# Slot-reuse ordering in the kernel's own planner, and the DRAM scratch writes of the two block-transpose paths

A Trainium2 kernel in Tile, reviewed for correctness before it was run.

## The reference

~~~python
import numpy as np
import jax
import jax.numpy as jnp
def _softmax(x, axis=-1):
    return jax.nn.softmax(x, axis=axis)
def _gelu(x):
    return jax.nn.gelu(x, approximate=True)
def _silu(x):
    return jax.nn.silu(x)
def _sigmoid(x):
    return jax.nn.sigmoid(x)
def _layernorm(x, axis=-1, eps=1e-5):
    m = jnp.mean(x, axis=axis, keepdims=True)
    v = jnp.var(x, axis=axis, keepdims=True)
    return (x - m) / jnp.sqrt(v + eps)
def _scatter_add(tgt, idx, src, axis=0):
    return tgt.at[idx].add(src)
def _segment_sum(src, seg, n):
    return jax.ops.segment_sum(src, seg, n)
kernel_name = 'mk_adj_resnorm_d4_adj_512_bc7d25'
def setup_inputs(seed: int = 0):
    np.random.seed(seed)
    _w = jnp.asarray
    def _rec_inputs():
        import jax
        import jax.numpy as jnp
        _gk = jax.random.key(seed)
        x = -0.0002928 + 1 * jax.random.normal(jax.random.fold_in(_gk, 1), (128, 128, 512), jnp.float32)
        _a = jax.random.bernoulli(jax.random.fold_in(_gk, 2), 0.125, (128, 128, 128))
        _a = jnp.logical_or(_a, jnp.eye(128, dtype=bool))
        _af = _a.astype(jnp.float32)
        _af = _af * jax.random.uniform(jax.random.fold_in(_gk, 3), (128, 128, 128), jnp.float32, 0.05, 1)
        adj = _af
        return x, adj
    x, adj = _rec_inputs()
    def _L0_gnn_setup():
        import jax, jax.numpy as jnp
        import numpy as np
        N = 8192
        F = 512
        C = 512
        key = jax.random.key(seed)
        k1, k2, k3 = jax.random.split(key, 3)
        X = jax.random.normal(k1, (1, N, F), dtype=jnp.float32)
        A = jax.random.uniform(k2, (1, N, N), dtype=jnp.float32)
        kernel = jax.random.normal(k3, (F, C), dtype=jnp.float32) * (1.0 / np.sqrt(F))
        bias = jnp.zeros((C,), dtype=jnp.float32)
        return {'X': X, 'A': A, 'kernel': kernel, 'bias': bias}
    _L0_gnn_all = _L0_gnn_setup()
    _L0_gnn_in = {k: v for k, v in _L0_gnn_all.items() if k in ('kernel', 'bias', )}
    del _L0_gnn_all
    def _L1_gnn_setup():
        import jax, jax.numpy as jnp
        import numpy as np
        IN_DIM = 512
        ATT_DIM = 64
        B, N = (4, 4096)
        key = jax.random.key(seed)
        k1, k2, k3, k4 = jax.random.split(key, 4)
        x = jax.random.normal(k1, (B, N, IN_DIM), dtype=jnp.float32)
        adj_matrix = (jax.random.uniform(k2, (B, N, N)) < 0.05).astype(jnp.float32)
        W_qk = jax.random.normal(k3, (2 * ATT_DIM, IN_DIM), dtype=jnp.float32) / np.sqrt(IN_DIM)
        W_v = jax.random.normal(k4, (IN_DIM, IN_DIM), dtype=jnp.float32) / np.sqrt(IN_DIM)
        return {'x': x, 'adj_matrix': adj_matrix, 'W_qk': W_qk, 'W_v': W_v}
    _L1_gnn_all = _L1_gnn_setup()
    _L1_gnn_in = {k: v for k, v in _L1_gnn_all.items() if k in ('W_qk', 'W_v', )}
    del _L1_gnn_all
    def _L2_gnn_setup():
        import jax, jax.numpy as jnp
        import numpy as np
        EPS = 1e-06
        key = jax.random.key(seed)
        k1, k2, k3 = jax.random.split(key, 3)
        B, N, F, O = (8, 4096, 512, 512)
        x = jax.random.normal(k1, (B, N, F), dtype=jnp.float32)
        adj = jax.random.uniform(k2, (B, N, N), dtype=jnp.float32)
        W = jax.random.normal(k3, (O, 2 * F), dtype=jnp.float32) * (1.0 / np.sqrt(2 * F))
        return {'x': x, 'adj': adj, 'W': W}
    _L2_gnn_all = _L2_gnn_setup()
    _L2_gnn_in = {k: v for k, v in _L2_gnn_all.items() if k in ('W', )}
    del _L2_gnn_all
    def _L3_gnn_setup():
        import jax, jax.numpy as jnp
        import numpy as np
        B, N, F_IN, F_OUT = (8, 2048, 512, 512)
        key = jax.random.key(seed)
        k1, k2, k3, k4 = jax.random.split(key, 4)
        X = jax.random.normal(k1, (B, N, F_IN), dtype=jnp.float32)
        A = jax.random.uniform(k2, (B, N, N), dtype=jnp.float32)
        bound = 1.0 / np.sqrt(F_IN)
        W = jax.random.uniform(k3, (F_IN, F_OUT), dtype=jnp.float32, minval=-bound, maxval=bound)
        b = jax.random.uniform(k4, (F_OUT,), dtype=jnp.float32, minval=-bound, maxval=bound)
        return {'X': X, 'A': A, 'W': W, 'b': b}
    _L3_gnn_all = _L3_gnn_setup()
    _L3_gnn_in = {k: v for k, v in _L3_gnn_all.items() if k in ('W', 'b', )}
    del _L3_gnn_all
    return {
        "x": x,
        "adj": adj,
        "L0_gnn_kernel": _L0_gnn_in["kernel"],
        "L0_gnn_bias": _L0_gnn_in["bias"],
        "L1_gnn_W_qk": _L1_gnn_in["W_qk"],
        "L1_gnn_W_v": _L1_gnn_in["W_v"],
        "L2_gnn_W": _L2_gnn_in["W"],
        "L3_gnn_W": _L3_gnn_in["W"],
        "L3_gnn_b": _L3_gnn_in["b"],
    }
def reference(x, adj, L0_gnn_kernel, L0_gnn_bias, L1_gnn_W_qk, L1_gnn_W_v, L2_gnn_W, L3_gnn_W, L3_gnn_b):
    import jax
    import jax.numpy as jnp
    def _L0_gnn_ref(X, A, kernel, bias):
        import jax, jax.numpy as jnp
        import numpy as np
        N = 8192
        F = 512
        C = 512
        Ah = A + jnp.eye(A.shape[-1], dtype=A.dtype)[None, :, :]
        dh = jax.lax.rsqrt(jnp.sum(Ah, axis=-1))
        An = dh[:, :, None] * Ah * dh[:, None, :]
        out = jnp.einsum('bnm,bmf,fc->bnc', An, X, kernel) + bias
        return jax.nn.relu(out)
    def _L1_gnn_ref(x, adj_matrix, W_qk, W_v):
        import jax, jax.numpy as jnp
        import numpy as np
        IN_DIM = 512
        ATT_DIM = 64
        B, N = (4, 4096)
        qk = jnp.einsum('bnd,ed->bne', x, W_qk)
        q, k = jnp.split(qk, 2, axis=-1)
        v = jnp.einsum('bnd,ed->bne', x, W_v)
        inv_scale = 1.0 / ATT_DIM ** 0.5
        scores = jnp.einsum('bnd,bmd->bnm', q, k) * inv_scale
        w = jnp.sum(scores * adj_matrix, axis=-1, keepdims=True)
        w = jax.nn.softmax(w, axis=1)
        return w * v
    def _L2_gnn_ref(x, adj, W):
        import jax, jax.numpy as jnp
        import numpy as np
        EPS = 1e-06
        deg = jnp.sum(adj, axis=-1, keepdims=True)
        agg = jnp.einsum('bij,bjf->bif', adj, x) / jnp.maximum(deg, EPS)
        cat = jnp.concatenate([x, agg], axis=2)
        out = jnp.einsum('bnf,of->bno', cat, W)
        return jax.nn.relu(out)
    def _L3_gnn_ref(X, A, W, b):
        import jax, jax.numpy as jnp
        import numpy as np
        B, N, F_IN, F_OUT = (8, 2048, 512, 512)
        A_hat = A + jnp.eye(A.shape[-1], dtype=A.dtype)
        d_inv_sqrt = A_hat.sum(axis=-1) ** (-0.5)
        L = A_hat * d_inv_sqrt[:, :, None] * d_inv_sqrt[:, None, :]
        x = X @ W + b
        return jnp.einsum('bij,bjf->bif', L, x)
    x = _layernorm(x + _L0_gnn_ref(x, adj, L0_gnn_kernel, L0_gnn_bias), axis=-1)
    x = _layernorm(x + _L1_gnn_ref(x, adj, L1_gnn_W_qk, L1_gnn_W_v), axis=-1)
    x = _layernorm(x + _L2_gnn_ref(x, adj, L2_gnn_W), axis=-1)
    x = _layernorm(x + _L3_gnn_ref(x, adj, L3_gnn_W, L3_gnn_b), axis=-1)
    return x
~~~

## The kernel before

This version deadlocked:

~~~text
DeadlockException: Deadlock detected!
Tile ana_2_355 (needed by I-356, InstTensorTensor from kernel.py::207) is waiting for a slot of tag 'ana' of pool 'ap' (bufs=1); all of that tag's slots are held by ana_1_164.
If the tiles on a line above must be live at the same time, raise bufs= for their tag or give some of them another tag.
  line 657, in kernel: with tile.TileContext(nc) as tc:
~~~

~~~python
from contextlib import ExitStack, contextmanager
import numpy as np
import concourse.bass as bass
import concourse.tile as tile
from concourse import mybir
from concourse.masks import make_identity
from concourse._compat import with_exitstack
FP = mybir.dt.float32
AF = mybir.ActivationFunctionType
ALU = mybir.AluOpType
AX = mybir.AxisListType
P = 128
K = 32
Q = P // K
G = 4
F = 512
C = F // P
H = F // 2
ATT = 64
LN_EPS = 1e-5
DEG_EPS = 1e-6
B11, T1, B21, B22, T2, T3, T4 = range(7)
class Ref:
    def __init__(self, tile_, steps, idx, quads):
        self.tile, self.steps, self.idx, self.quads = tile_, steps, idx, quads
    def __getitem__(self, key):
        k = key if isinstance(key, tuple) else (key,)
        quads = self.quads
        if k[0] != slice(None):
            start, stop, _ = k[0].indices(P)
            quads = range(start // 32, (stop + 31) // 32)
        return Ref(self.tile, self.steps + (lambda v: v[key],), self.idx[k[1:]], quads)
    def rearrange(self, pattern, **sizes):
        left, right = (s.split()[1:] for s in pattern.replace("(", " ( ").replace(")", " ) ").split("->"))
        groups, names, inside = [], [], False
        for s in left:
            if s in "()":
                inside = s == "("
                if inside:
                    groups.append([])
            else:
                if not inside:
                    groups.append([])
                groups[-1].append(s)
        dims = {}
        for g, n in zip(groups, self.idx.shape):
            known = [sizes[s] for s in g if s in sizes]
            for s in g:
                dims[s] = sizes.get(s, n // int(np.prod(known, dtype=int)))
        names = [s for g in groups for s in g]
        order = [s for s in right if s not in "()"]
        idx = self.idx.reshape([dims[s] for s in names]).transpose([names.index(s) for s in order])
        shape, inside = [], False
        for s in right:
            if s == "(":
                inside, size = True, 1
            elif s == ")":
                inside = False
                shape.append(size)
            elif inside:
                size *= dims[s]
            else:
                shape.append(dims[s])
        return Ref(self.tile, self.steps + (lambda v: v.rearrange(pattern, **sizes),), idx.reshape(shape), self.quads)
    def to_broadcast(self, shape):
        return Ref(self.tile, self.steps + (lambda v: v.to_broadcast(shape),),
                   np.broadcast_to(self.idx, shape[1:]), self.quads)
    def real(self):
        v = self.tile.real()
        for s in self.steps:
            v = s(v)
        return v
    def blocks(self):
        return [(q, b) for b in np.unique(self.idx // 32).tolist() for q in self.quads]
class Whole(Ref):
    def __init__(self, tile_, steps=()):
        super().__init__(tile_, steps, np.zeros(1, dtype=int), range(1))
    def __getitem__(self, key):
        return Whole(self.tile, self.steps + (lambda v: v[key],))
    def rearrange(self, pattern, **sizes):
        return Whole(self.tile, self.steps + (lambda v: v.rearrange(pattern, **sizes),))
class Planned:
    def __init__(self, pool, shape, dtype, kw):
        self.args = pool, shape, dtype, kw
        self.value, self.ops, self.writer, self.readers = None, [], {}, {}
    def real(self):
        if self.value is None:
            pool, shape, dtype, kw = self.args
            self.value = pool.tile(shape, dtype, **kw)
        return self.value
class Op:
    def __init__(self, engine):
        self.engine, self.dur, self.lat, self.calls, self.preds, self.succs = engine, 0, 0, [], set(), []
        self.last, self.start, self.end = float("inf"), None, None
class Plan:
    ENGINES = ("tensor", "vector", "scalar", "gpsimd", "sync")
    HOP = 200
    def __init__(self, nc, est):
        self.nc, self.est, self.ops, self.tags, self.group, self.dram = nc, est, [], {}, None, None
        for e in self.ENGINES:
            setattr(self, e, Recorder(self, e))
    def tile(self, pool, shape, tag, name, bufs):
        t = Planned(pool, shape, FP, dict(tag=tag, name=name, bufs=bufs))
        self.tags.setdefault((id(pool), tag, bufs), []).append(t)
        if pool is self.dram:
            return Whole(t)
        return Ref(t, (), np.arange(int(np.prod(shape[1:]))).reshape(shape[1:]), range(P // 32))
    @contextmanager
    def unit(self):
        self.group = Op("tensor")
        yield
        self.close()
    def close(self):
        op, self.group = self.group, None
        self.ops.append(op)
    def record(self, engine, method, args, kw):
        op = self.group if self.group is not None and engine == "tensor" else Op(engine)
        op.calls.append((method, args, kw))
        dur, op.lat = self.est(engine, method, args, kw)
        op.dur += dur
        out = kw.get("out", args[0] if args else None)
        outs = [v for v in (out, kw.get("accum_out")) if isinstance(v, Ref)]
        ins = [v for k, v in list(enumerate(args)) + list(kw.items())
               if isinstance(v, Ref) and v is not out and k != "accum_out"]
        for v in ins:
            self.touch(op, v, False)
        for v in outs:
            self.touch(op, v, True)
        op.preds.discard(op)
        if op is not self.group:
            self.ops.append(op)
    def touch(self, op, ref, write):
        t = ref.tile
        if not t.ops or t.ops[-1] is not op:
            t.ops.append(op)
        for b in ref.blocks():
            w = t.writer.get(b)
            if w is not None:
                op.preds.add(w)
            if write:
                op.preds.update(t.readers.pop(b, ()))
                t.writer[b] = op
            else:
                t.readers.setdefault(b, set()).add(op)
    def schedule(self):
        number = {op: i for i, op in enumerate(self.ops)}
        for (_, tag, bufs), tiles in self.tags.items():
            used = []
            for t in sorted((t for t in tiles if t.ops), key=lambda t: number[t.ops[0]]):
                if len(used) == bufs:
                    old = used.pop(min(range(bufs), key=lambda i: number[used[i].ops[-1]]))
                    assert number[old.ops[-1]] < number[t.ops[0]], (tag, bufs)
                    t.ops[0].preds.update(old.ops)
                used.append(t)
        now = 0
        for op in self.ops:
            assert all(number[p] < number[op] for p in op.preds)
            for p in op.preds:
                p.succs.append(op)
            if op.engine == "tensor":
                op.last = now
                now += op.dur
        for op in reversed(self.ops):
            due = min([s.last - self.hop(op, s) for s in op.succs], default=now)
            op.last = min(op.last, due - op.dur)
        queue = {e: [] for e in self.ENGINES}
        waiting = {op: len(op.preds) for op in self.ops}
        free = dict.fromkeys(self.ENGINES, 0)
        pe = [op for op in self.ops if op.engine == "tensor"]
        for op in self.ops:
            if not op.preds:
                queue[op.engine].append((0, number[op], op))
        done = []
        while len(done) < len(self.ops):
            best = None
            for e in self.ENGINES:
                q = queue[e]
                if e == "tensor":
                    q = [c for c in q if c[2] is pe[0]]
                if not q:
                    continue
                at = max(free[e], min(c[0] for c in q))
                pick = min((c for c in q if c[0] <= at), key=lambda c: (c[2].last, c[1]))
                for c in q:
                    if at < c[0] < at + pick[2].dur and c[2].last < at + pick[2].dur and c[2].last < pick[2].last:
                        pick, at = c, c[0]
                if best is None or at < best[0]:
                    best = at, e, pick
            at, e, pick = best
            queue[e].remove(pick)
            op = pick[2]
            op.start, op.end = at, at + op.dur
            free[e] = op.end
            if e == "tensor":
                pe.pop(0)
            done.append(op)
            for s in op.succs:
                waiting[s] -= 1
                if not waiting[s]:
                    queue[s.engine].append((max(p.end + self.hop(p, s) for p in s.preds), number[s], s))
        return done
    def hop(self, p, s):
        return p.lat if p.engine == s.engine and p.engine != "sync" else p.lat + self.HOP
    def emit(self):
        for op in self.schedule():
            for method, args, kw in op.calls:
                getattr(getattr(self.nc, op.engine), method)(
                    *[v.real() if isinstance(v, Ref) else v for v in args],
                    **{k: v.real() if isinstance(v, Ref) else v for k, v in kw.items()})
class Recorder:
    def __init__(self, plan, engine):
        self.plan, self.engine = plan, engine
    def __getattr__(self, method):
        return lambda *args, **kw: self.plan.record(self.engine, method, args, kw)
class Pool:
    def __init__(self, plan, pool, bufs):
        self.plan, self.pool, self.bufs = plan, pool, bufs
    def tile(self, shape, dtype, tag, name, bufs=None):
        return self.plan.tile(self.pool, shape, tag, name, bufs or self.bufs)
def estimate(engine, method, args, kw):
    out = args[0]
    n = out.idx.size if isinstance(out, Ref) else 0
    if engine == "tensor":
        return (max(109, 0.85 * n) if method == "transpose" else 2 * max(100, 0.833 * n + 2.5)), 100
    if method == "dma_start":
        size = max(int(np.prod(v.shape)) if isinstance(v, bass.AP) else v.idx.size * 32 * len(v.quads) for v in args)
        return max(450, 4 * size / 190) if engine == "sync" else 450, 2500
    if engine == "scalar":
        return (380 if method == "activation" else 160) + 0.83 * n, 0
    if engine == "gpsimd":
        if ALU.pow in args:
            return 400 + 150 * n, 0
        return 200 + 2.09 * n, 0
    if method in ("bn_stats", "tensor_reduce"):
        n = args[1].idx.size
    return 160 + 1.04 * n, 0
@with_exitstack
def kernel_body(
    ctx: ExitStack,
    tc: tile.TileContext,
    x: bass.AP,
    adj: bass.AP,
    w0: bass.AP,
    b0: bass.AP,
    wqkT: bass.AP,
    wvT: bass.AP,
    w2T: bass.AP,
    w3: bass.AP,
    b3: bass.AP,
    out: bass.AP,
):
    nc = Plan(tc.nc, estimate)
    B = x.shape[0]
    NT = B // G
    const = Pool(nc, ctx.enter_context(tc.tile_pool(name="const", bufs=1)), 1)
    xp = Pool(nc, ctx.enter_context(tc.tile_pool(name="xp", bufs=3)), 3)
    ap = Pool(nc, ctx.enter_context(tc.tile_pool(name="ap", bufs=2)), 2)
    tp = Pool(nc, ctx.enter_context(tc.tile_pool(name="tp", bufs=4)), 4)
    sp = Pool(nc, ctx.enter_context(tc.tile_pool(name="sp", bufs=4)), 4)
    ps_b = Pool(nc, ctx.enter_context(tc.tile_pool(name="ps_b", bufs=5, space=bass.MemoryType.PSUM)), 5)
    nc.dram = ctx.enter_context(tc.tile_pool(name="scratch", bufs=2, space=bass.MemoryType.DRAM))
    scratch = Pool(nc, nc.dram, 2)
    ps_t = Pool(nc, ctx.enter_context(tc.tile_pool(name="ps_t", bufs=3, space=bass.MemoryType.PSUM)), 3)
    ctx.enter_context(tc.manual_schedule())
    st = {}
    def load(t):
        a = ap.tile([P, G, P], FP, tag="adj", name=f"adj_{t}", bufs=2)
        nc.sync.dma_start(a, adj[t * G:(t + 1) * G].rearrange("g n m -> n g m"))
        xi = xp.tile([P, G, F], FP, tag="x", name=f"x_{t}")
        nc.sync.dma_start(xi, x[t * G:(t + 1) * G].rearrange("g n f -> n g f"))
        st["adj", t], st["x", t] = a, xi
    load(0)
    def weight(src, name, queue, turned=False):
        w = const.tile([P, 7, 2, H], FP, tag=name, name=name)
        for h in range(2):
            for j in range(2):
                s = src[:, j * H:(j + 1) * H]
                if turned:
                    s = s.rearrange("(b h c k) m -> h b k c m", b=Q, h=2, c=2)[h]
                    for b in range(Q):
                        queue.dma_start(w[b * K:(b + 1) * K, 2 * h + j], s[b])
                else:
                    queue.dma_start(w[:, 2 * h + j], s.rearrange("(h c p) m -> h p c m", h=2, c=2)[h])
        return w
    def weight_sums(w, eng):
        eng.tensor_tensor(w[:, T3], w[:, B22], w[:, T1], ALU.subtract)
        eng.tensor_tensor(w[:, T1], w[:, T1], w[:, B11], ALU.subtract)
        eng.tensor_tensor(w[:, T2], w[:, B22], w[:, T1], ALU.subtract)
        eng.tensor_tensor(w[:, T4], w[:, B21], w[:, T2], ALU.subtract)
    def broadcast_row(src, name, queue):
        r = const.tile([P, F], FP, tag=name, name=name)
        queue.dma_start(r, bass.AP(tensor=src.tensor, offset=src.offset, ap=[[0, P], [1, F]]))
        return r
    ident = const.tile([P, P], FP, tag="ident", name="ident")
    make_identity(tc.nc, ident.real())
    nhalf = const.tile([P, G], FP, tag="nhalf", name="nhalf")
    nc.vector.memset(nhalf, -0.5)
    w0_sb = weight(w0, "w0_sb", nc.scalar)
    b0_sb = broadcast_row(b0, "b0_sb", nc.scalar)
    wqk_sb = const.tile([P, C, 2 * ATT], FP, tag="wqk_sb", name="wqk_sb")
    nc.sync.dma_start(wqk_sb, wqkT.rearrange("(c p) m -> p c m", p=P))
    wv_sb = weight(wvT, "wv_sb", nc.sync)
    load(1)
    w2x_sb = weight(w2T[0:F, :], "w2x_sb", nc.sync, turned=True)
    w2a_sb = weight(w2T[F:2 * F, :], "w2a_sb", nc.sync)
    w3_sb = weight(w3, "w3_sb", nc.sync)
    b3_sb = broadcast_row(b3, "b3_sb", nc.sync)
    def per_graph(v):
        return v[:, :, None].to_broadcast([P, G, P])
    def prep_rows(t):
        a = st["adj", t]
        deg = sp.tile([P, G], FP, tag="deg", name=f"deg_{t}")
        nc.vector.tensor_reduce(deg, a, AX.X, ALU.add)
        dh = sp.tile([P, G], FP, tag="dh", name=f"dh_{t}")
        nc.vector.tensor_scalar(dh, deg, 1.0, None, ALU.add)
        d = sp.tile([P, G], FP, tag="d", name=f"d_{t}")
        nc.gpsimd.tensor_tensor(d, dh, nhalf, ALU.pow)
        dm = sp.tile([P, G], FP, tag="dm", name=f"dm_{t}")
        nc.vector.tensor_scalar(dm, deg, DEG_EPS, None, ALU.max)
        rdeg = sp.tile([P, G], FP, tag="rdeg", name=f"rdeg_{t}")
        nc.vector.reciprocal(rdeg, dm)
        ana = ap.tile([P, 2, G, P], FP, tag="ana", name=f"ana_{t}", bufs=1)
        nc.vector.tensor_tensor(ana[:, 0], a, ident[:, None, :].to_broadcast([P, G, P]), ALU.add)
        nc.vector.tensor_tensor(ana[:, 0], ana[:, 0], per_graph(d), ALU.mult)
        nc.vector.tensor_tensor(ana[:, 1], a, per_graph(rdeg), ALU.mult)
        st["ana", t], st["d", t], st["dm", t] = ana, d, dm
    def prep_tiles(t):
        st["anT", t] = ap.tile([P, G, P], FP, tag="anT", name=f"anT_{t}", bufs=3)
        st["arT", t] = ap.tile([P, G, P], FP, tag="arT", name=f"arT_{t}", bufs=2)
        return st["anT", t], st["arT", t], st.pop(("ana", t)), st["d", t]
    def prep_transpose(t):
        anT, arT, ana, d = prep_tiles(t)
        for i, done in ((0, lambda p: nc.vector.tensor_tensor(anT, p, per_graph(d), ALU.mult)),
                        (1, lambda p: nc.scalar.copy(arT, p))):
            p = ps_t.tile([P, G, P], FP, tag="pt", name=f"p_a{i}_{t}")
            with nc.unit():
                for g in range(G):
                    nc.tensor.transpose(p[:, g, :], ana[:, i, g, :], ident)
            done(p)
    def prep_turn(t):
        anT, arT, ana, d = prep_tiles(t)
        s = scratch.tile([Q, P, 2 * G, K], FP, tag="sa", name=f"sa_{t}")
        nc.sync.dma_start(s.rearrange("b n e j -> n e b j"), ana.rearrange("p k g (b j) -> p (k g) b j", b=Q))
        y = ap.tile([P, Q, 2 * G, K], FP, tag="ya", name=f"ya_{t}", bufs=1)
        for b in range(Q):
            nc.sync.dma_start(y[b * K:(b + 1) * K], s[b].rearrange("(a i) e j -> i a e j", i=K))
        nc.vector.transpose(anT.rearrange("p g (a i) -> p a g i", a=Q), y[:, :, 0:G, :])
        nc.vector.tensor_tensor(anT, anT, per_graph(d), ALU.mult)
        nc.vector.transpose(arT.rearrange("p g (a i) -> p a g i", a=Q), y[:, :, G:2 * G, :])
    def left(name, t):
        st[name, t] = tp.tile([P, G, C, P], FP, tag="left", name=f"{name}_{t}")
    def aggregate(name, t, g, aT):
        xin = st["x", t]
        p = ps_t.tile([P, C, P], FP, tag="pt", name=f"p_{name}_{t}_{g}")
        with nc.unit():
            for c in range(C):
                nc.tensor.matmul(p[:, c, :], xin[:, g, c * P:(c + 1) * P], aT[:, g, :], start=True, stop=True)
        nc.scalar.copy(st[name, t][:, g], p)
    def transpose_x(name, t, g):
        xin = st["x", t]
        p = ps_t.tile([P, C, P], FP, tag="pt", name=f"p_{name}_{t}_{g}")
        with nc.unit():
            for c in range(C):
                nc.tensor.transpose(p[:, c, :], xin[:, g, c * P:(c + 1) * P], ident)
        nc.scalar.copy(st[name, t][:, g], p)
    def turn_x(name, t, r):
        z = st["x", t].rearrange("p (q r) f -> p q r f", r=2)[:, :, r]
        s = scratch.tile([Q, P, 2, P], FP, tag="sx", name=f"{name}s_{t}_{r}")
        nc.sync.dma_start(s.rearrange("b n q f -> n q b f"), z.rearrange("p q (b f) -> p q b f", b=Q))
        y = tp.tile([P, Q, 2, P], FP, tag="y", name=f"{name}y_{t}_{r}", bufs=2)
        for b in range(Q):
            nc.sync.dma_start(y[b * K:(b + 1) * K], s[b].rearrange("(a i) q f -> i a q f", i=K))
        for q in range(2):
            nc.vector.transpose(st[name, t][:, 2 * q + r].rearrange("p c (a i) -> p a c i", a=Q),
                                y[:, :, q].rearrange("p a (c j) -> p a c j", c=C))
    def left_sums(name, t, eng=nc.gpsimd):
        a = st[name, t].rearrange("p (q r) (h c) n -> p q r h c n", r=2, h=2)
        a11, a12, a21, a22 = a[:, :, 0, 0], a[:, :, 0, 1], a[:, :, 1, 0], a[:, :, 1, 1]
        s1, s2, s3, s4 = (tp.tile([P, 2, 2, P], FP, tag=f"s{i}", name=f"{name}s{i}_{t}", bufs=3) for i in (1, 2, 3, 4))
        eng.tensor_tensor(s1, a21, a22, ALU.add)
        eng.tensor_tensor(s2, s1, a11, ALU.subtract)
        eng.tensor_tensor(s3, a11, a21, ALU.subtract)
        eng.tensor_tensor(s4, a12, s2, ALU.subtract)
        st[name, t] = {B11: a11, B21: a12, B22: s4, T4: a22, T1: s1, T2: s2, T3: s3}
    tails = []
    def finish_tails():
        while tails:
            tails.pop(0)()
    def project(name, t, parts, first, c11, fin, hooks=None, after=lambda: None, early=True):
        hooks = hooks or {}
        def region():
            return ps_b.tile([P, 2, H], FP, tag="pb", name=f"p_{name}_{t}")
        def product(p, k, fresh):
            with nc.unit():
                for q in range(2):
                    for i, (left_, w) in enumerate(parts):
                        for c in range(2):
                            nc.tensor.matmul(p[:, q, :], left_[k][:, q, c, :], w[:, k, c, :],
                                             start=(fresh and q == 0 and i == 0 and c == 0),
                                             stop=(i == len(parts) - 1 and c == 1), skip_group_check=True)
            for f in hooks.get(k, ()):
                f()
        def block(tag):
            return tp.tile([P, 2, H], FP, tag=tag, name=f"{tag}_{name}_{t}", bufs=1 if tag in ("u5", "sb") else 2)
        g, q, v = region(), None, None
        product(g, B11, True)
        sa, sb = first(g, block)
        finish_tails()
        if early:
            product(g, B21, False)
            c11(g, block)
        q = region()
        product(q, T1, True)
        u5 = block("u5")
        nc.vector.tensor_tensor(u5, q, sb, ALU.add)
        if not early:
            product(g, B21, False)
            c11(g, block)
        v = region()
        product(v, T2, True)
        u2 = block("u2")
        nc.vector.tensor_tensor(u2, v, sb, ALU.add)
        product(q, B22, False)
        nc.vector.tensor_tensor(u2, q, u2, ALU.add)
        fin(0, 1, u2)
        norm_stats(name, t, 0)
        product(v, T3, False)
        nc.vector.tensor_tensor(u5, v, u5, ALU.add)
        fin(1, 1, u5)
        def tail():
            product(v, T4, False)
            nc.vector.tensor_tensor(sa, v, sa, ALU.add)
            fin(1, 0, sa)
            norm_stats(name, t, 1)
            after()
        tails.append(tail)
    def half(z, r, h):
        return z.rearrange("p (q r) f -> p q r f", r=2)[:, :, r, h * H:(h + 1) * H]
    def copy_first(p, block):
        s = block("s")
        nc.scalar.copy(s, p)
        return s, s
    def norm_stats(name, t, r):
        z = st["x", t]
        mv = sp.tile([P, 2, 2], FP, tag="mv", name=f"mv{name}_{t}_{r}")
        for q in range(2):
            s = sp.tile([P, 6], FP, tag="bn", name=f"bn{name}_{t}_{r}_{q}")
            nc.vector.bn_stats(s, z[:, 2 * q + r, :])
            nc.vector.bn_aggr(mv[:, q, :], s)
        rstd = sp.tile([P, 2], FP, tag="rstd", name=f"rstd{name}_{t}_{r}")
        mr = sp.tile([P, 2], FP, tag="mr", name=f"mr{name}_{t}_{r}")
        nmr = sp.tile([P, 2], FP, tag="nmr", name=f"nmr{name}_{t}_{r}")
        nc.gpsimd.tensor_scalar(rstd, mv[:, :, 1], LN_EPS, None, ALU.add)
        nc.gpsimd.tensor_tensor(rstd, rstd, nhalf[:, 0:2], ALU.pow)
        nc.gpsimd.tensor_tensor(mr, mv[:, :, 0], rstd, ALU.mult)
        nc.scalar.mul(nmr, mr, -1.0)
        for q in range(2):
            zg = z[:, 2 * q + r, :]
            nc.scalar.activation(zg, zg, AF.Identity, bias=nmr[:, q:q + 1], scale=rstd[:, q:q + 1])
    def l0_agg(t, eng=nc.gpsimd):
        left("agg0", t)
        for g in range(G):
            aggregate("agg0", t, g, st["anT", t])
        left_sums("agg0", t, eng)
    def relu_add(t):
        def fin(r, h, blk):
            z = half(st["x", t], r, h)
            nc.vector.scalar_tensor_tensor(z, blk, 0.0, z, ALU.max, ALU.add)
        return fin
    def bias(h):
        return b0_sb[:, None, h * H:(h + 1) * H].to_broadcast([P, 2, H])
    def l0_out(t, hooks=None):
        fin = relu_add(t)
        def first(p, block):
            sa, sb = copy_first(p, block)[0], block("sb")
            nc.gpsimd.tensor_tensor(sb, sa, bias(1), ALU.add)
            nc.gpsimd.tensor_tensor(sa, sa, bias(0), ALU.add)
            return sa, sb
        def c11(p, block):
            c = block("u2")
            nc.vector.tensor_tensor(c, p, bias(0), ALU.add)
            fin(0, 0, c)
        project("o0", t, [(st.pop(("agg0", t)), w0_sb)], first, c11, fin, hooks)
    def l1_xT(t):
        left("xT1", t)
        for g in (0, 2, 1, 3):
            transpose_x("xT1", t, g)
    def l1_qk(t):
        xT = st.pop(("x1T", t))
        p = ps_t.tile([P, G, 2 * ATT], FP, tag="pt", name=f"p_qk_{t}")
        with nc.unit():
            for g in range(G):
                for c in range(C):
                    nc.tensor.matmul(p[:, g, :], xT[:, g, c, :], wqk_sb[:, c, :], start=(c == 0), stop=(c == C - 1))
        kd = tp.tile([P, G, ATT + 1], FP, tag="kd", name=f"kd_{t}", bufs=1)
        nc.scalar.copy(kd[:, :, 0:ATT], p[:, :, ATT:2 * ATT])
        nc.scalar.copy(kd[:, :, ATT], st["d", t])
        qs = tp.tile([P, G, ATT], FP, tag="qs", name=f"qs_{t}", bufs=1)
        nc.scalar.mul(qs, p[:, :, 0:ATT], 1.0 / ATT ** 0.5)
        st["qk", t] = qs, kd
    def l1_scores(t):
        qs, kd = st.pop(("qk", t))
        d, dm = st["d", t], st["dm", t]
        p = ps_t.tile([P, G, ATT + 1], FP, tag="pt", name=f"p_sc_{t}")
        with nc.unit():
            for g in range(G):
                nc.tensor.matmul(p[:, g, :], st["arT", t][:, g, :], kd[:, g, :], start=True, stop=True)
        w = sp.tile([P, G], FP, tag="w", name=f"w_{t}")
        scr = tp.tile([P, G, ATT], FP, tag="scr", name=f"scr_{t}", bufs=1)
        nc.vector.tensor_tensor(scr, p[:, :, 0:ATT], qs, ALU.mult)
        nc.vector.tensor_reduce(w, scr, AX.X, ALU.add)
        nc.vector.tensor_tensor(w, w, dm, ALU.mult)
        rs = sp.tile([P, G], FP, tag="rs", name=f"rs_{t}")
        nc.vector.tensor_tensor(rs, p[:, :, ATT], dm, ALU.mult)
        nc.vector.tensor_tensor(rs, rs, d, ALU.add)
        nc.vector.tensor_tensor(rs, rs, d, ALU.mult)
        st["w", t], st["rs", t] = w, rs
    def l1_softmax(t):
        p = ps_t.tile([P, P], FP, tag="pt", name=f"p_w_{t}")
        nc.tensor.transpose(p[:G, :], st.pop(("w", t)), ident)
        mx = sp.tile([G, 1], FP, tag="mx", name=f"mx_{t}")
        nc.vector.tensor_reduce(mx, p[:G, :], AX.X, ALU.max)
        nmx = sp.tile([G, 1], FP, tag="nmx", name=f"nmx_{t}")
        nc.vector.tensor_scalar(nmx, mx, -1.0, None, ALU.mult)
        e = sp.tile([G, P], FP, tag="e", name=f"e_{t}", bufs=2)
        ssum = sp.tile([G, 1], FP, tag="ssum", name=f"ssum_{t}")
        nc.scalar.activation(e, p[:G, :], AF.Exp, bias=nmx, scale=1.0, accum_out=ssum)
        rsum = sp.tile([G, 1], FP, tag="rsum", name=f"rsum_{t}")
        nc.vector.reciprocal(rsum, ssum)
        nc.vector.tensor_scalar(e, e, rsum, None, ALU.mult)
        st["e", t] = e
    def l1_weights(t):
        p = ps_t.tile([P, P], FP, tag="pt", name=f"p_ws_{t}")
        nc.tensor.transpose(p[:, :G], st.pop(("e", t)), ident[:G, :G])
        ws = sp.tile([P, G], FP, tag="ws", name=f"ws_{t}")
        nc.vector.tensor_copy(ws, p[:, :G])
        st["ws", t] = ws
    def l1_out(t, hooks=None):
        z = st["x", t]
        def fin(r, h, blk):
            for q in range(2):
                g = 2 * q + r
                zg = z[:, g, h * H:(h + 1) * H]
                nc.vector.scalar_tensor_tensor(zg, blk[:, q, :], st["ws", t][:, g:g + 1], zg, ALU.mult, ALU.add)
        project("v", t, [(st.pop(("xT1", t)), wv_sb)], copy_first, lambda p, b: fin(0, 0, p), fin, hooks,
                early=False)
    def l2_turn(t):
        left("xT2", t)
        for r in range(2):
            turn_x("xT2", t, r)
        left_sums("xT2", t)
    def l2_agg(t):
        left("agg2", t)
        for g in (0, 2, 1, 3):
            aggregate("agg2", t, g, st["arT", t])
        left_sums("agg2", t)
    def l2_out(t, hooks=None):
        fin = relu_add(t)
        project("o2", t, [(st.pop(("xT2", t)), w2x_sb), (st.pop(("agg2", t)), w2a_sb)],
                copy_first, lambda p, b: fin(0, 0, p), fin, hooks)
    def l3_agg(t):
        left("agg3", t)
        for g in (0, 2, 1, 3):
            aggregate("agg3", t, g, st["anT", t])
        left_sums("agg3", t)
    def l3_bias(t):
        z = st["x", t]
        for g in range(G):
            nc.vector.scalar_tensor_tensor(z[:, g, :], b3_sb, st["rs", t][:, g:g + 1], z[:, g, :],
                                           ALU.mult, ALU.add)
    def l3_out(t, hooks=None):
        def fin(r, h, blk):
            z = half(st["x", t], r, h)
            nc.vector.tensor_tensor(z, blk, z, ALU.add)
        project("o3", t, [(st.pop(("agg3", t)), w3_sb)], copy_first, lambda p, b: fin(0, 0, p), fin, hooks,
                after=lambda: store(t))
    def store(t):
        nc.sync.dma_start(out[t * G:(t + 1) * G].rearrange("g n f -> n g f"), st["x", t])
        for k in [k for k in st if k[1] == t]:
            del st[k]
    prep_rows(0)
    prep_transpose(0)
    weight_sums(w0_sb, nc.gpsimd)
    l0_agg(0, nc.vector)
    for t in range(NT + 1):
        a, b = t < NT, t >= 1
        more = t + 1 < NT
        u = t - 1
        def scores_in():
            l1_xT(t)
            st["x1T", t] = st["xT1", t]
            left_sums("xT1", t)
        if a:
            l0_out(t)
        if more:
            if b:
                load(t + 1)
            prep_rows(t + 1)
            if b:
                prep_turn(t + 1)
        if not b:
            weight_sums(wv_sb, nc.vector)
            for w in (w2x_sb, w2a_sb, w3_sb):
                weight_sums(w, nc.gpsimd)
        if a and b:
            l2_out(u, {T2: [scores_in], B22: [lambda: l1_qk(t)], T3: [lambda: l1_scores(t)],
                       T4: [lambda: l1_softmax(t)]})
        elif b:
            l2_out(u)
        else:
            finish_tails()
            scores_in()
            l1_qk(t)
            l1_scores(t)
            l1_softmax(t)
            prep_transpose(t + 1)
        if more:
            l0_agg(t + 1)
        finish_tails()
        if a:
            l1_out(t, {T1: [lambda: l1_weights(t)], T3: [lambda: l3_agg(u)] if b else []})
        elif b:
            l3_agg(u)
        if b:
            l3_bias(u)
            l3_out(u)
        else:
            finish_tails()
        if a:
            l2_turn(t)
            l2_agg(t)
    finish_tails()
    nc.emit()
def kernel(**inputs):
    import numpy as np
    import concourse.bacc as bacc
    from concourse.bass_utils import run_bass_kernel_spmd
    layouts = [
        ("x", lambda v: v),
        ("adj", lambda v: v),
        ("L0_gnn_kernel", lambda v: v),
        ("L0_gnn_bias", lambda v: v),
        ("L1_gnn_W_qk", lambda v: v.T),
        ("L1_gnn_W_v", lambda v: v.T),
        ("L2_gnn_W", lambda v: v.T),
        ("L3_gnn_W", lambda v: v),
        ("L3_gnn_b", lambda v: v),
    ]
    nc = bacc.Bacc("TRN2", target_bir_lowering=False, num_devices=1)
    arrays, args = {}, []
    for name, lay in layouts:
        a = np.ascontiguousarray(lay(np.asarray(inputs[name])))
        arrays[f"in_{name}_dram"] = a
        args.append(nc.dram_tensor(f"in_{name}_dram", a.shape, mybir.dt.from_np(a.dtype), kind="ExternalInput").ap())
    shape = inputs["x"].shape
    args.append(nc.dram_tensor("out_0_dram", shape, FP, kind="ExternalOutput").ap())
    with tile.TileContext(nc) as tc:
        kernel_body(tc, *args)
    r = run_bass_kernel_spmd(nc, [arrays], core_ids=[0])
    return r.results[0]["out_0_dram"]
~~~

## The change

Apart from `make_identity`, the kernel records every instruction in a plan, orders it with its own list scheduler and emits it under manual scheduling. The change makes every operation that can start a reused tile, not only the first recorded one, wait for all operations of the tile whose slot it takes. It also splits the scratch stores of `prep_turn` and `turn_x` into several DMAs of simpler shape. The data layout and the arithmetic stay the same.

~~~diff
--- before.py
+++ after.py
@@ -149,9 +149,11 @@
             for t in sorted((t for t in tiles if t.ops), key=lambda t: number[t.ops[0]]):
                 if len(used) == bufs:
                     old = used.pop(min(range(bufs), key=lambda i: number[used[i].ops[-1]]))
                     assert number[old.ops[-1]] < number[t.ops[0]], (tag, bufs)
-                    t.ops[0].preds.update(old.ops)
+                    for op in t.ops:
+                        if op.preds.isdisjoint(t.ops):
+                            op.preds.update(old.ops)
                 used.append(t)
         now = 0
         for op in self.ops:
             assert all(number[p] < number[op] for p in op.preds)
@@ -339,9 +341,10 @@
             done(p)
     def prep_turn(t):
         anT, arT, ana, d = prep_tiles(t)
         s = scratch.tile([Q, P, 2 * G, K], FP, tag="sa", name=f"sa_{t}")
-        nc.sync.dma_start(s.rearrange("b n e j -> n e b j"), ana.rearrange("p k g (b j) -> p (k g) b j", b=Q))
+        for b in range(Q):
+            nc.sync.dma_start(s[b], ana[:, :, :, b * K:(b + 1) * K].rearrange("p k g j -> p (k g) j"))
         y = ap.tile([P, Q, 2 * G, K], FP, tag="ya", name=f"ya_{t}", bufs=1)
         for b in range(Q):
             nc.sync.dma_start(y[b * K:(b + 1) * K], s[b].rearrange("(a i) e j -> i a e j", i=K))
         nc.vector.transpose(anT.rearrange("p g (a i) -> p a g i", a=Q), y[:, :, 0:G, :])
@@ -365,9 +368,10 @@
         nc.scalar.copy(st[name, t][:, g], p)
     def turn_x(name, t, r):
         z = st["x", t].rearrange("p (q r) f -> p q r f", r=2)[:, :, r]
         s = scratch.tile([Q, P, 2, P], FP, tag="sx", name=f"{name}s_{t}_{r}")
-        nc.sync.dma_start(s.rearrange("b n q f -> n q b f"), z.rearrange("p q (b f) -> p q b f", b=Q))
+        for q in range(2):
+            nc.sync.dma_start(s[:, :, q].rearrange("b n f -> n b f"), z[:, q].rearrange("p (b f) -> p b f", b=Q))
         y = tp.tile([P, Q, 2, P], FP, tag="y", name=f"{name}y_{t}_{r}", bufs=2)
         for b in range(Q):
             nc.sync.dma_start(y[b * K:(b + 1) * K], s[b].rearrange("(a i) q f -> i a q f", i=K))
         for q in range(2):
~~~

## The check

The check is the build for the chip, then a run in the instruction-level simulator with its race detector on. The run must end, and the outputs must be finite and agree with the reference within bounds. The ways it can end:

A. it passes
B. a data race: two accesses to the same memory (SBUF, PSUM or DRAM) that nothing orders, a PSUM bank conflict among them
C. a semaphore race: a wait that different increments can meet, or an increment or clear that is not ordered with a wait and can change what the wait sees
D. deadlock or hang: instructions wait on each other for ever, whether the build finds the cycle, the simulator stops, or the run times out
E. NaN or inf turns up in an output or on the way
F. wrong values: finite, but they differ from the reference by more than the check allows
G. a read of memory that was never written or still holds another tile's data, or an access out of bounds
H. the build refuses the kernel: no space, an operand or instruction that the hardware rules do not allow, or a check of the builder such as low-precision accumulation
I. the chip stops the program with an error

## The review, before the run

**Slot order (the earlier deadlock).** `prep_rows` writes `ana[:, 0]` and `ana[:, 1]` independently. The second needs only `a` and `rdeg`, so with edges on `t.ops[0]` alone it could be emitted ahead of the last reads of the previous `ana`.

The new loop adds `old.ops` to every op with `op.preds.isdisjoint(t.ops)`. Any other op of the tile has a predecessor inside the tile, and following predecessors back must end at such a root. So every op of `t` follows every op of `old`.

Each tag then splits into at most `bufs` chains with one live tile per chain, in emission order. At a tile's first write some slot's accessors have all been emitted, so slot waits only look backward. The same rule covers `ya` (four independent quadrant DMAs, bufs=1), `left` (one root per graph) and `y`.

**Can the planner stall?** `assert number[old.ops[-1]] < number[t.ops[0]]` means each new edge goes from a lower number to a higher one. PE order is also recording order, so the lowest unfinished op is always ready.

**Lifetimes.**
- `x` (bufs=3): `store(t-2)` is recorded in the tail that `l0_out(t)` runs, before `load(t+1)`.
- `anT` (3): the last use is `l3_agg(u)`, one iteration after `l2_agg`.
- `arT` (2): the last use is `l2_agg(t)`.
- `ana` (1): `prep_turn(t)` is recorded before `prep_rows(t+1)`.

**Scratch stores.**
- `s[b]` is [128, 8, 32]. The source `ana[..., b*K:(b+1)*K]` merges (k g) at stride 128 to the same shape, and four stores cover `sa`.
- In `turn_x`, `s[:, :, q]` as n b f is [128, 4, 128], the same as `z[:, q]`. Two stores cover `sx`, so nothing is read unwritten.
- The plan treats scratch as one block, so loads follow all stores. The framework supplies the real waits.

**Block transposes.** `y[b*32+i, a, e, j]` holds `ana[a*32+i, e, b*32+j]`. The Trainium skill's VectorE page says the engine transposes independent 32×32 blocks, so partition b*32+j receives node a*32+i, which is `anT[m, g, n]`.

For x, partition b*32+j and chunk c hold feature b*128+c*32+j. The turned `w2x` rows `(b h c k)` use b*128+(2h+c)*32+k, which matches.

**Seven-product algebra.** T1=B12−B11, T2=B22−T1, T3=B22−B12, and T4 is negated. C12=P1+P6+P5+P3, C22=P1+P5+P6+P7, and C21=P1+P6+P7 plus the negated product. All agree with `project`. `sb` carries bias half 1 and `sa` carries half 0.

**PSUM.** There are 5+3 one-bank tiles. Only the first matmul of a region has `start`. The Trainium skill's PSUM page says this clears the whole bank's bits, so the q=1 half overwrites first and later products accumulate. `l1_qk` starts each graph only after the previous group has closed.

**Phase order.** Tails run before their readers: l0's before `scores_in`, l2's before `l3_agg`, l1's before `l2_turn`. `l3_bias` follows `l3_agg`. `l1_weights` runs at T1, before the delayed `c11` with `early=False`. In-place operands count as writes, which still depend on the previous writer.

**Space, bytes per partition.** const 78368, xp 24576, ap 22528, tp about 80928, sp about 3200, in total about 209600. The SBUF page leaves about 208 KiB (212992). This is tight but fits, and the change adds no SBUF tile.

**Numerics.** Everything is fp32. The variance is biased, as in the reference. The softmax subtracts its maximum over nodes. `rs` = d(Σ A d + d) carries the L3 bias correctly.

**Least trust.** The earlier build stopped at the slot check, so nothing after it is proven here. The place to distrust is the pair of `nc.vector.transpose` calls on three-free-dimension views fed through DRAM scratch: their block order in the simulator, and the tracking of interleaved `s[:, :, q]` writes against `s[b]` reads. Flattened 32-column blocks give the right result, and conservative overlap tracking orders the accesses.

Chances: A 79%, B 4%, C 1%, D 6%, E 1%, F 4%, G 1%, H 3%, I 1%.
Forecast: A

## The result

The version passed the check.

## Why

**The slot order is what the earlier run decides.** The holder comes first in code order. With `t` = 0, `prep_rows(t + 1)` records `ana_1`, and `prep_transpose(t + 1)` records its last reads later in the same trip. The waiter, `ana_2`, is recorded by `prep_rows(t + 1)` with `t` = 1. Waiting for `ana_1` is therefore legal in code order.

The old planner put the reuse edges only on the first recorded op: `t.ops[0].preds.update(old.ops)`. For `ana` that op is the add into `ana[:, 0]`, and the multiply into `ana[:, 0]` depends on it. The multiply into `ana[:, 1]` reads only `a` and `per_graph(rdeg)`. It touches other 32-column blocks, so it had no edge to `ana_1`.

Its inputs are ready early. `adj_2` takes the slot of `adj_0`, which is last read in `prep_rows(0)`, while the transposes of `ana_1` wait their turn in the recorded PE order. The planner could emit the multiply first. Under `tc.manual_schedule()`, with `bufs=1`, a first write ahead of the holder's last read asks for a slot that only later instructions can free, and it holds up everything behind it on its engine; if that read depends on any of it, the build deadlocks. The message, "all of that tag's slots are held by ana_1_164", fits this. The line it gives, kernel.py::207, is the common call in `emit`, so the choice of op comes from the code and not from the message.

**Why the new edges are enough.** `if op.preds.isdisjoint(t.ops):` is true for every op of the tile that has no predecessor inside the tile. Predecessors have lower numbers, which `assert all(number[p] < number[op] for p in op.preds)` checks. Following them back inside the tile must end at such an op, and that op now waits for all of `old.ops`. No op of a reused tile can be emitted before the old tile is finished. This also covers `ya` and `y`, with four independent loads each, and `left`, with four independent graph writes.

The new edges cannot form a cycle, because `assert number[old.ops[-1]] < number[t.ops[0]]` makes them point forward.

**Scratch.** `for b in range(Q)` with `s[b]` covers all of `sa`, and `for q in range(2)` with `s[:, :, q]` covers all of `sx`. `Whole` gives a scratch tile a single block, so each store depends on the one before and every load on the last store. Leaving out one `b` or one `q` would make the loads read unwritten scratch (not run).

**Accumulation.** `start=(fresh and q == 0 and i == 0 and c == 0)` clears the bank's written bits, not its data, once per region. The q = 1 half overwrites first, and later products add. A `start` at q = 1 as well would clear the bits of the q = 0 columns, so the region's second product would overwrite there instead of adding (not run).

**Space.** The review's total of about 209600 bytes per partition is under 212992, and the build accepted it.

**Not settled.** Both changes arrived together. No run shown has the planner change without the split stores, or the reverse. Whether the old store shapes would have built and passed is not shown, since the earlier version stopped on the slot. The margin between the outputs and the bounds is not shown either.

## On a chip

A simulator pass does not show the numbers a chip would give for `AF.Exp`: the Trainium skill's ScalarE page has it read from tables and measured up to 165 ULP off, and nothing shown says how the simulator computes it. How the chip computes `ALU.pow` on GpSimd, on which every `rstd` and `d` rests, is likewise covered by nothing shown.

## The review in hindsight

The forecast was right. The deciding step was the root argument: "Any other op of the tile has a predecessor inside the tile, and following predecessors back must end at such a root." It turns the one-line condition into a statement about every op of a reused tile. The review then applied it to `ya`, `left` and `y`, where the message had named only `ana`. It also checked that the edges cannot stall the planner, through the forward-pointing assert and the PE recording order.

The review said that `ana[:, 1]` "could be emitted ahead of the last reads of the previous `ana`" without showing why its inputs are ready that early. The `adj` slots show it: `adj_2` reuses the slot of `adj_0`, which is free after `prep_rows(0)`.

Its place of least trust, the transpose views and the interleaved scratch writes, held. For the transposes the review had index equations for `ya` and for the turned `w2x` rows, on the assumption of flattened 32-column blocks; for the order of the interleaved scratch accesses it relied on the framework's overlap tracking.

## What to carry to other kernels

When a planner reorders instructions and a tile has several independent first writers, a slot-reuse edge on the first recorded one is not enough. It is enough that every op that can start the tile follows every op of the old tile. Look for tiles written in parts by ops that do not depend on each other, and ask how early each one's inputs are ready. When one transfer is split into several, check that the pieces cover the whole tile and that readers wait for all of them.
